# A change to a kernel

A Trainium2 kernel in raw Bass. Each change is traced through the code before it is run; then its result is given, and at the end why.

## The inputs

The reference program's inputs, by name, type and shape:

~~~text
L0_attn_x: float32 [4, 2048, 256]
L0_attn_rkv_w: float32 [1536, 256]
L0_attn_out_w: float32 [256, 512]
L0_attn_time_decay: float32 [256]
L0_attn_time_first: float32 [256]
L0_attn_time_decay_rev: float32 [256]
L0_attn_time_first_rev: float32 [256]
L0_ffn_gate_w: float32 [32, 256]
L0_ffn_gate_b: float32 [32]
L0_ffn_w1: float32 [32, 257, 1024]
L0_ffn_w2: float32 [32, 1025, 256]
L1_attn_wq: float32 [256, 256]
L1_attn_wk: float32 [256, 256]
L1_attn_wv: float32 [256, 256]
L1_ffn_router_prob: float32 [4, 512, 4]
L1_ffn_norm_w: float32 [256]
L1_ffn_norm_b: float32 [256]
L1_ffn_q_w: float32 [256, 256]
L1_ffn_q_b: float32 [256]
L1_ffn_k_w: float32 [256, 256]
L1_ffn_k_b: float32 [256]
L1_ffn_v_w: float32 [256, 256]
L1_ffn_v_b: float32 [256]
L1_ffn_o_w: float32 [256, 256]
L1_ffn_o_b: float32 [256]
~~~

## The kernel

This version passes the check below. Parts that the changes do not touch are left out, as marked.

~~~python
from contextlib import ExitStack
import concourse.bass as bass
from concourse import mybir
F32 = mybir.dt.float32
F32R = mybir.dt.float32r
ALU = mybir.AluOpType
ACT = mybir.ActivationFunctionType
AX_X = mybir.AxisListType.X
P = 128
B, T, D = 4, 2048, 256
TOK = B * T
GT = 512
J = GT // P
NG = TOK // GT
CC = D // P
EPS = 1e-5
def wait(eng, sem, value, step=None):
    if isinstance(value, int):
        if value > 0:
            eng.wait_ge(sem, value)
        return
    eng.wait_ge(sem, value)
    if step is not None:
        eng.sem_inc(step, 1)
# ... lines 25 to 37 left out
    def __init__(self, eng, sem, per_round, step=None):
        self.eng, self.sem, self.per, self.step = eng, sem, per_round, step
# ... lines 40 to 48 left out
    def link(self, ins, apart=False):
# ... lines 50 to 60 left out
    def sb(self, name, shape, dt=F32):
        return self.ctx.enter_context(self.nc.sbuf_tensor(f"{self.tag}_{name}", shape, dt))
    def ps(self, name, shape, dt=F32):
        return self.ctx.enter_context(self.nc.psum_tensor(f"{self.tag}_{name}", shape, dt))
    def sem(self, name):
        self.sems.append(self.nc.alloc_semaphore(name=f"{self.tag}_{name}"))
        return self.sems[-1]
def group(v, g):
    if isinstance(g, int):
        return v[g]
    n = len(v.shape)
    axes = " ".join("abcdef"[:n - 1])
# ... lines 73 to 78 stand in the diff
        ins = nc.vector.bn_stats(stats[:, j, :], src[:, j, :])
    ch.link(ins, apart=True)
    for j in range(J):
        ins = nc.vector.bn_aggr(mv[:, j, :], stats[:, j, :])
    ins.then_inc(var_ready, 1)
def ln_rstd(nc, ch, mv, veps, rstd, nhalf, rstd_ready):
    ch.link(nc.gpsimd.tensor_scalar(veps[:, :], mv[:, :, 1], EPS, None, ALU.add))
    nc.gpsimd.tensor_tensor(rstd[:, :], veps[:, :], nhalf[:, :], ALU.pow).then_inc(rstd_ready, 1)
def ln_apply(nc, src, mv, rstd, dst):
    for j in range(J):
        ins = nc.vector.tensor_scalar(dst[:, j, :], src[:, j, :], mv[:, j, 0:1], rstd[:, j:j + 1],
                                      ALU.subtract, ALU.mult)
    return ins
def phase_norm_x(nc, x_v, ident_d, xnT_d):
    NX = 4
    with ExitStack() as ctx:
        m = Mem(nc, ctx, "nx")
        X = [m.sb(f"X{u}", [P, J, D]) for u in range(NX)]
        XN, XT = ([m.sb(f"XN{u}", [P, J, D]) for u in range(2)], [m.sb(f"XT{u}", [P, CC, GT]) for u in range(3)])
        ST = [m.sb(f"ST{u}", [P, J, 6]) for u in range(2)]
# ... lines 99 to 101 left out
        RS = [m.sb(f"RS{u}", [P, J]) for u in range(2)]
        ident = m.sb("ident", [P, P])
        PT = [m.ps(f"PT{u}", [P, CC, GT]) for u in range(2)]
        x_ld = [m.sem(f"x_ld{u}") for u in range(NX)]
# ... lines 106 to 111 left out
        def _(sp):
            for g in range(NG):
                wait(sp, xn_done, g - NX + 1)
                sp.dma_start(X[g % NX][:, :, :], group(x_v, g)).then_inc(x_ld[g % NX], 16)
# ... lines 116 to 118 left out
        def _(pool):
            nc.gpsimd.memset(nhalf[:, :], -0.5).then_inc(half_set, 1)
            pool.wait_ge(half_set, 1)
            for g in range(NG):
                wait(pool, var, g + 1)
                nc.gpsimd.tensor_scalar(VE[g % 2][:, :], MV[g % 2][:, :, 1], EPS, None, ALU.add).then_inc(eps, 1)
                wait(pool, eps, g + 1)
                wait(pool, xn_done, g - 1)
                nc.gpsimd.tensor_tensor(RS[g % 2][:, :], VE[g % 2][:, :], nhalf[:, :], ALU.pow).then_inc(rs, 1)
# ... lines 128 to 140 left out
        def _(act):
            for g in range(NG):
# ... lines 143 to 147 left out
                act.dma_start(group(out_v, g), XT[u][:, :, :]).then_inc(t_st[u], 16)
# ... lines 149 to 151 left out
        def _(dve):
            def stats(g):
                wait(dve, x_ld[g % NX], 16 * (g // NX + 1))
# ... lines 155 to 194 left out
def phase_attention(nc, tag, H, DH, scale, qk_d, v_d, out_d, ident_d, units=None):
    N = len(units) if units else B * H
    NBLK = T // P
    W = 512
    NCH = T // W
    NQ = 3 * DH
    TWO = NQ + 2 <= 64
    HALVES = (0, 64) if TWO else (0,)
    VW = 32
    NSB = NCH * NBLK
    NPB = 36
    NBUF = 4
    NQB = NBUF if TWO else 3
# ... lines 208 to 214 stand in the diff
    MXW = 2 if TWO else 1
    NMX = NSB // MXW
    RING = 2 if TWO else 3
    SITEMS = NSB + 1 + TWO
# ... lines 219 to 229 left out
    PARTS = 2 if TWO else 1
# ... lines 231 to 237 left out
    def later(n, d):
        return not isinstance(n, int) or n + d < N
# ... lines 240 to 267 left out
    with ExitStack() as ctx:
# ... lines 269 to 279 left out
        if TWO:
            O = [m.sb(f"O{u}", [P, NBLK, DH]) for u in range(2)]
            REC = [m.sb(f"REC{u}", [P, W // P, NCH]) for u in range(2)]
            FO = [m.sb(f"FO{u}", [P, W]) for u in range(2)]
        else:
# ... lines 285 to 287 left out
            O = [m.sb(f"O{u}", [P, W]) for u in range(2)]
# ... lines 289 to 301 left out
        ostored = [m.sem(f"ostored{u}") for u in range(2)]
# ... lines 303 to 340 left out
        def _(sp):
            sp.dma_start(ident[:, :], ident_d).then_inc(const_ld, 16)
            def load_lanes(it):
                u = it % NQB
                wait(sp, av_done, NBLK * (it - NQB + 1))
                for bh, c, e, count in runs(it):
# ... lines 347 to 349 left out
                    if bh in FRESH[it] and (bh, e) == next(lane for lane in units[it] if lane[0] == bh):
                        k_at = KSLOT[bh]
                        for k, part in enumerate((0, 1, 0)):
                            sp.dma_start(KT[k_at][k * DH:(k + 1) * DH, :].bitcast(F32),
                                         qk_d[1, part][bh]).then_inc(loaded[u], 16)
                        sp.dma_start(VS[k_at][:, :, :], v_d[bh]).then_inc(loaded[u], 16)
            def load(it, s):
# ... lines 357 to 359 left out
                for h in HALVES:
                    for k, part in enumerate((0, 0, 1)):
                        sp.dma_start(QT[u][h + k * DH:h + (k + 1) * DH, :].bitcast(F32),
                                     group(qk_d[0, part], it)).then_inc(loaded[u], 16)
                    for k, part in enumerate((0, 1, 0)):
                        sp.dma_start(KT[u][h + k * DH:h + (k + 1) * DH, :].bitcast(F32),
                                     group(qk_d[1, part], it)).then_inc(loaded[u], 16)
                sp.dma_start(VS[u][:, :, :], group(v_d, it)).then_inc(loaded[u], 16)
# ... lines 368 to 371 left out
                        row = h + NQ + a
                        sp.dma_start(q_of(s)[row:row + 1, :].bitcast(F32),
                                     NMR[:, a, :].bitcast(F32)).then_inc(mrow, 16)
# ... lines 375 to 381 stand in the diff
                                 O[s % 2][c * DH:(c + 1) * DH, :]).then_inc(ostored[s % 2], 16)
            if TWO:
                for it in range(3):
# ... lines 385 to 398 left out
            def window(n, s):
                if TWO and later(n, 3):
                    load(n + 3, s + 3)
                if not TWO and later(n, NQB - 1):
# ... lines 403 to 409 left out
            for u in range(2):
                sp.wait_ge(ostored[u], 16 * NSTORE * len(range(u, N, 2)))
        @block.gpsimd
        def _(pool):
# ... lines 414 to 425 left out
            def normalise_turned(it, s):
                fo = FO[s % 2][:, :].rearrange("p (j c d) -> p j c d", j=W // P, c=NCH)
                out = O[s % 2][:, :, :].rearrange("p (c j) d -> p j c d", c=NCH)
                wait(pool, ostored[s % 2], 8 * NSTORE * it - 8 * NSTORE * (s % 2), pool_step)
                wait(pool, rec_done, it + 1, pool_step)
                nc.gpsimd.tensor_tensor(out, fo[:, :, :, 0:DH],
                                        REC[s % 2][:, :, :].to_broadcast([P, W // P, NCH, DH]),
                                        ALU.mult).then_inc(norm_done, 1)
            def add(it, i, kb):
# ... lines 435 to 445 left out
                nc.gpsimd.tensor_tensor(total[:, :, :], other, PB[:, k:k + NCH, :], ALU.add).then_inc(sum_done, 1)
# ... lines 447 to 664 left out
def phase_wkv(nc, xnT_d, wT_d, decay_d, first_d, ident_d, ycat_d):
# ... lines 666 to 669 left out
    with ExitStack() as ctx:
# ... lines 671 to 674 left out
        XT = [m.sb(f"XT{u}", [P, CC, T]) for u in range(2)]
# ... lines 676 to 687 left out
        stored, x_ld = ([m.sem(f"{q}{u}") for u in range(2)] for q in ("stored", "x_ld"))
# ... lines 689 to 805 left out
        def _(pool):
            for g in range(B * NU):
# ... lines 808 to 815 left out
                nc.gpsimd.tensor_tensor(T2[s][:, :], E2[s][:, :], V[s][:, :], ALU.mult).then_inc(pv, 1)
        @block.vector
        def _(dve):
            dve.wait_ge(const_ld, 64)
            dve.wait_ge(w_exp, 1)
            nc.vector.tensor_scalar(w[:, :], w[:, :], -1.0, None, ALU.mult).then_inc(w_ready, 1)
# ... lines 822 to 824 left out
            nc.vector.tensor_tensor(pc[:, :], w[:, :], u_[:, :], ALU.add).then_inc(w_ready, 1)
# ... lines 826 to 851 left out
            def sums(b, n):
# ... lines 853 to 855 left out
                nc.vector.tensor_tensor_scan(NUM[s][:, 1:TC + 1], E1S[s][:, :], EV[s][:, :], NUM[s][:, 0:1],
                                             ALU.mult, ALU.add).then_inc(num_done, 1)
                wait(dve, ex, 4 * g + 4)
                nc.vector.tensor_tensor_scan(DEN[s][:, 1:TC + 1], E1S[s][:, :], E2S[s][:, :], DEN[s][:, 0:1],
                                             ALU.mult, ALU.add).then_inc(den_done, 1)
                wait(dve, n_put, g - 1)
                wait(dve, num_done, g + 1)
                nc.vector.tensor_tensor(T1[s][:, :], E1[s][:, :], NUM[s][:, 0:TC], ALU.mult).then_inc(t1_done, 1)
# ... lines 864 to 866 left out
                nc.vector.tensor_tensor(PD[s][:, :], E1[s][:, :], DEN[s][:, 0:TC], ALU.mult).then_inc(t3_done, 1)
# ... lines 868 to 871 left out
            def denominator(b, n):
                s, g = n % 2, NU * b + n
                wait(dve, t3_done, g + 1)
                nc.vector.tensor_tensor(PD[s][:, :], PD[s][:, :], E2[s][:, :], ALU.add).then_inc(d_done, 1)
                wait(dve, er_min, g + 1)
                wait(dve, d_done, g + 1)
                nc.vector.scalar_tensor_tensor(out=PD[s][:, :], in0=ER[s][:, :], scalar=1.0, in1=PD[s][:, :],
                                               op0=ALU.add, op1=ALU.mult).then_inc(p_done, 1)
            def result(b, n):
# ... lines 881 to 885 left out
                nc.vector.tensor_tensor(timed(Y[s][:, :], dr), NP[:, :], G[s][:, :], ALU.mult).then_inc(y_done, 1)
# ... lines 887 to 902 left out
EXPERTS = 32
HEADS1, DH1 = 16, 16
HEADS2, DH2 = 8, 32
def phase_gate(nc, y_d, ow_d, x_d, xnew_d, xn_d, ident_d, gw_d, gb_d, lg_d):
    E4 = T // GT
    NGR = B * E4
    NX, NC = 3, 2 * CC
    tag = "r2"
    with ExitStack() as ctx:
        m = Mem(nc, ctx, tag)
        A = [m.sb(f"A{u}", [P, NC, GT]) for u in range(2)]
        X = [m.sb(f"X{u}", [P, J, D]) for u in range(NX)]
        XN = [m.sb(f"XN{u}", [P, J, D]) for u in range(2)]
        XT = [m.sb(f"XT{u}", [P, CC, GT]) for u in range(2)]
        LG = [m.sb(f"LG{u}", [EXPERTS, GT]) for u in range(2)]
        OW, OC = (m.sb(q, [P, NC, D]) for q in ("OW", "OC"))
        OST = m.sb("OST", [P, NC, 6])
        OMV = m.sb("OMV", [P, NC, 2])
        ST0, ST1 = (m.sb(q, [P, J, 6]) for q in ("ST0", "ST1"))
        MV0, MV1 = (m.sb(q, [P, J, 2]) for q in ("MV0", "MV1"))
        VE0, VE1, RS0, RS1, nhalf = (m.sb(q, [P, J]) for q in ("VE0", "VE1", "RS0", "RS1", "nhalf"))
# ... lines 924 to 926 left out
        PA = [m.ps(f"PA{u}", [P, J, D]) for u in range(2)]
        PT = m.ps("PT", [P, CC, GT])
        PG = m.ps("PG", [EXPERTS, GT])
        const_ld, ow_ld, half_set, o_stat, o_var, o_cent, a_done, stat0, stat1, var0, var1, eps0, eps1, rs0, rs1 = (
            m.sem(n) for n in ("const_ld", "ow_ld", "half_set", "o_stat", "o_var", "o_cent", "a_done", "stat0",
# ... lines 932 to 934 left out
        x_ld, x_st = ([m.sem(f"{n}{u}") for u in range(NX)] for n in ("x_ld", "x_st"))
        a_ld, n_st, l_st = ([m.sem(f"{n}{u}") for u in range(2)] for n in ("a_ld", "n_st", "l_st"))
        block = ctx.enter_context(nc.Block())
        @block.sync
        def _(sp):
            def load_a(g):
                wait(sp, a_done, g - 1)
                sp.dma_start(A[g % 2][:, :, :], group(y_d.rearrange("q p (g t) -> g p q t", t=GT), g))\
                    .then_inc(a_ld[g % 2], 16)
            def load_x(g):
                u = g % NX
                wait(sp, xn_done, g - NX + 1)
                wait(sp, x_st[u], 16 * (g // NX))
# ... lines 948 to 957 stand in the diff
                sp.dma_start(lg_d[b][:, e * GT:(e + 1) * GT], LG[g % 2][:, :]).then_inc(l_st[g % 2], 16)
            sp.dma_start(OW[:, :, :], ow_d.rearrange("(q p) n -> p q n", p=P)).then_inc(ow_ld, 16)
            load_a(0)
# ... lines 961 to 978 left out
            for u in range(NX):
                sp.wait_ge(x_st[u], 16 * len(range(u, NGR, NX)))
            for u in range(2):
                sp.wait_ge(n_st[u], 8 * NGR)
                sp.wait_ge(l_st[u], 8 * NGR)
        @block.gpsimd
        def _(pool):
            nc.gpsimd.memset(nhalf[:, :], -0.5).then_inc(half_set, 1)
            pool.wait_ge(half_set, 1)
            def scale0(g):
                wait(pool, var0, g + 1)
                nc.gpsimd.tensor_scalar(VE0[:, :], MV0[:, :, 1], EPS, None, ALU.add).then_inc(eps0, 1)
                wait(pool, eps0, g + 1)
                nc.gpsimd.tensor_tensor(RS0[:, :], VE0[:, :], nhalf[:, :], ALU.pow).then_inc(rs0, 1)
            def scale1(g):
                wait(pool, var1, g + 1)
                nc.gpsimd.tensor_scalar(VE1[:, :], MV1[:, :, 1], EPS, None, ALU.add).then_inc(eps1, 1)
# ... lines 996 to 1003 left out
        def _(pe):
            def source(g):
                u = g % 2
                wait(pe, a_ld[u], 16 * (g // 2 + 1))
# ... lines 1008 to 1012 left out
                ins.then_inc(a_done, 1)
# ... lines 1014 to 1042 left out
        def _(act):
# ... lines 1044 to 1051 left out
            def take_logits(g):
                wait(act, gated, g + 1)
                wait(act, l_st[g % 2], 16 * (g // 2))
                nc.scalar.activation(LG[g % 2][:, :], PG[:, :], ACT.Identity, bias=GB[:, 0:1]).then_inc(logits, 1)
# ... lines 1056 to 1062 left out
        def _(dve):
            def stats_a(g):
                wait(dve, a_done, g + 1)
# ... lines 1066 to 1072 left out
            def add(g):
                u = g % NX
                wait(dve, rs0, g + 1)
                wait(dve, x_ld[u], 16 * (g // NX + 1))
# ... lines 1077 to 1090 left out
            def normed(g):
                wait(dve, rs1, g + 1)
                wait(dve, turned, g - 1)
                wait(dve, n_st[g % 2], 16 * (g // 2))
# ... lines 1095 to 1099 left out
            for q in range(NC):
                ins = nc.vector.bn_stats(OST[:, q, :], OW[:, q, :])
# ... lines 1102 to 1111 left out
            for g in range(NGR):
                add(g)
# ... lines 1114 to 1117 left out
def phase_sliced(nc, ao_d, x_d, xnew_d, scales, ident_d, w_d, bias_d, nw_d, nb_d, qk_d, v_d):
    E4 = T // GT
    NGR = B * E4
    H, DH = HEADS2, DH2
    NX = 3
# ... lines 1123 to 1129 stand in the diff
        ST0, ST1 = (m.sb(q, [P, J, 6]) for q in ("ST0", "ST1"))
        MV0, MV1 = (m.sb(q, [P, J, 2]) for q in ("MV0", "MV1"))
        VE0, RS0 = (m.sb(q, [P, J]) for q in ("VE0", "RS0"))
        VE1 = m.sb("VE1", [P, 2, J])
# ... lines 1134 to 1137 left out
        NW, NB = (m.sb(q, [P, CC]) for q in ("NW", "NB"))
# ... lines 1139 to 1141 left out
        BCE = m.sb("BCE", [P, E4, 2 * CC])
        BVE = m.sb("BVE", [P, E4, D])
        HI = [m.sb(f"HI{u}", [P, 4, GT], F32R) for u in range(2)]
        LO = [m.sb(f"LO{u}", [P, 4, GT], F32R) for u in range(2)]
        VB = [m.sb(f"VB{u}", [P, H, J, DH]) for u in range(2)]
        PT = m.ps("PT", [P, CC, GT])
        PO = [m.ps(f"PO{a}", [P, CC, GT]) for a in range(2)]
# ... lines 1149 to 1155 left out
        a_ld, x_ld = ([m.sem(f"{n}{u}") for u in range(NX)] for n in ("a_ld", "x_ld"))
        xs_st, l_st = ([m.sem(f"{n}{u}") for u in range(2)] for n in ("xs_st", "l_st"))
# ... lines 1158 to 1162 left out
        def so_far(g, q):
            return sum(len(parts(i)) for i in range(g)) + parts(g).index(q) + 1 if g >= 0 else 0
        @block.sync
        def _(sp):
# ... lines 1167 to 1182 stand in the diff
                qk = qk_d.rearrange("a l (b h) d t -> b a l (h d) t", b=B)[b]
                for a in range(2):
                    cs, k = (CC, P) if a else (len(rows(e)), rows(e)[0])
                    wait(sp, lo_done, so_far(g, CC * a + cs - 1))
                    for part, tile in enumerate((HI, LO)):
                        out = qk[a, part].rearrange("(c p) t -> p c t", p=P)
                        sp.dma_start(out[0:k, 0:cs, e * GT:(e + 1) * GT],
                                     tile[u][0:k, CC * a:CC * a + cs, :].bitcast(F32)).then_inc(l_st[u], 16)
# ... lines 1191 to 1196 left out
            with nc.allow_non_contiguous_dma(reason="columns of features"):
                sp.dma_start(BC[:, :], bias_d[0:2].rearrange("a (c p) -> p (a c)", p=P)).then_inc(const_ld, 16)
                sp.dma_start(NW[:, :], nw_d.rearrange("(c p) -> p c", p=P)).then_inc(const_ld, 16)
                sp.dma_start(NB[:, :], nb_d.rearrange("(c p) -> p c", p=P)).then_inc(const_ld, 16)
# ... lines 1201 to 1209 left out
            for u in range(2):
                sp.wait_ge(xs_st[u], 8 * NGR)
                sp.wait_ge(l_st[u], 40 * NGR)
        @block.gpsimd
        def _(pool):
            nc.gpsimd.memset(nhalf[:, :, :], -0.5).then_inc(half_set, 1)
            pool.wait_ge(half_set, 1)
            def scale0(g):
                wait(pool, var0, g + 1)
                nc.gpsimd.tensor_scalar(VE0[:, :], MV0[:, :, 1], EPS, None, ALU.add).then_inc(eps0, 1)
                wait(pool, eps0, g + 1)
                nc.gpsimd.tensor_tensor(RS0[:, :], VE0[:, :], nhalf[:, 0, :], ALU.pow).then_inc(rs0, 1)
            def scale1(g):
                wait(pool, var1, g + 1)
                nc.gpsimd.tensor_scalar(VE1[:, 0, :], MV1[:, :, 1], 1.0 + EPS, EPS * EPS, ALU.mult,
                                        ALU.add).then_inc(eps1, 1)
                nc.gpsimd.tensor_scalar(VE1[:, 1, :], MV1[:, :, 1], EPS, None, ALU.add).then_inc(eps1, 1)
# ... lines 1227 to 1281 left out
        def _(act):
            def shifted(g):
# ... lines 1284 to 1286 left out
                wait(act, xs_st[u], 16 * (g // 2))
                for j in range(J):
                    ins = nc.scalar.activation(XS[u][:, j, :], X[g % NX][:, j, :], ACT.Identity,
                                               bias=NB0[u][:, j:j + 1])
# ... lines 1291 to 1295 left out
            def high(g):
                e, u = g % E4, g % 2
                wait(act, l_st[u], 80 * (g // 2))
                for a in range(2):
                    wait(act, proj, 2 * g + a + 1)
                    for c in range(CC if a else len(rows(e))):
                        q = a * CC + c
                        nc.scalar.activation(HI[u][:, q, :], PO[a][:, c, :], ACT.Identity,
                                             bias=BCE[:, e, q:q + 1]).then_inc(hi_done, 1)
# ... lines 1305 to 1307 left out
                copy_turned(g)
                high(g)
        @block.vector
        def _(dve):
# ... lines 1312 to 1318 stand in the diff
                    ins = nc.vector.bn_aggr(MV0[:, j, :], ST0[:, j, :])
                ins.then_inc(var0, 1)
            def add(g):
                u = g % NX
# ... lines 1323 to 1331 stand in the diff
                                               op0=ALU.mult, op1=ALU.mult).then_inc(nb0_done, 1)
            def stats_x(g):
                wait(dve, x_sum, g + 1)
                for j in range(J):
                    ins = nc.vector.bn_stats(ST1[:, j, :], X[g % NX][:, j, :])
# ... lines 1337 to 1341 left out
            def inner(g):
# ... lines 1343 to 1345 left out
                for j in range(J):
                    ins = nc.vector.tensor_scalar(XI[u][:, j, :], X[g % NX][:, j, :], MV1[:, j, 0:1],
                                                  scales[:, g, 0, j:j + 1], ALU.subtract, ALU.mult)
# ... lines 1349 to 1358 left out
            def values(g):
# ... lines 1360 to 1362 left out
                nc.vector.tensor_tensor(VB[u][:, :, :, :], PV[:, :, :].rearrange("p j (h d) -> p h j d", d=DH),
                                        bv, ALU.add).then_inc(v_done, 1)
            stats_a(0)
            dve.wait_ge(const_ld, 16 * 6)
            for c in range(CC):
                nc.vector.tensor_copy(NBB[:, c, :], NB[:, c:c + 1].to_broadcast([P, P])).then_inc(nb_wide, 1)
            for c in range(CC):
                nc.vector.tensor_scalar(WS[:, c, :], WQ[:, c, :], NW[:, c:c + 1], None, ALU.mult).then_inc(w_scaled, 1)
            for g in range(NGR):
# ... lines 1372 to 1376 left out
                if g == 0:
                    dve.wait_ge(b_put, 1)
                    nc.vector.tensor_tensor(BCE[:, :, :],
                                            PO[0][:, 0, 0:E4 * 2 * CC].rearrange("p (e q) -> p e q", q=2 * CC),
                                            BC[:, :].unsqueeze(1).to_broadcast([P, E4, 2 * CC]),
                                            ALU.add).then_inc(b_done, 1)
                    nc.vector.tensor_tensor(BVE[:, :, :], PV[:, :, :],
                                            BV[:, :].unsqueeze(1).to_broadcast([P, E4, D]), ALU.add).then_inc(b_done, 1)
# ... lines 1385 to 1390 left out
def phase_rope(nc, routed_d, eo_d, x_d, xnew_d, ident_d, w_d, rope_d, qk_d, v_d):
    E4 = T // GT
    NGR = B * E4
    H, DH = HEADS1, DH1
    VW = 32
    NX = 3
    NBK = T // P
    tag = "r4"
    with ExitStack() as ctx:
        m = Mem(nc, ctx, tag)
        A = [m.sb(f"A{u}", [EXPERTS, GT]) for u in range(NX)]
        X = [m.sb(f"X{u}", [P, J, D]) for u in range(NX)]
        XT = [m.sb(f"XT{u}", [P, CC, GT]) for u in range(2)]
        O, OC = (m.sb(q, [EXPERTS, B, D]) for q in ("O", "OC"))
        OST = m.sb("OST", [EXPERTS, B, 6])
        OMV = m.sb("OMV", [EXPERTS, B, 2])
        ST0, ST1 = (m.sb(q, [P, J, 6]) for q in ("ST0", "ST1"))
        MV0, MV1 = (m.sb(q, [P, J, 2]) for q in ("MV0", "MV1"))
        VE0, VE1, RS0 = (m.sb(q, [P, J]) for q in ("VE0", "VE1", "RS0"))
# ... lines 1410 to 1420 left out
        LO = [m.sb(f"LO{u}", [P, 4, GT], F32R) for u in range(2)]
        VB = [m.sb(f"VB{u}", [P, H, J, VW]) for u in range(2)]
        PA = m.ps("PA", [P, J, D])
        PT = m.ps("PT", [P, CC, GT])
        QK = [m.ps(f"QK{u}", [P, 2 * D]) for u in range(2)]
        PV = m.ps("PV", [P, 2, D])
        PQ = m.ps("PQ", [P, GT])
# ... lines 1428 to 1430 left out
        a_done, stat0, stat1, var0, var1, eps0, eps1, rs0, rs1, x_sum, turned, xt, half_turned = (m.sem(n) for n in (
            "a_done", "stat0", "stat1", "var0", "var1", "eps0", "eps1", "rs0", "rs1", "x_sum", "turned", "xt",
# ... lines 1433 to 1435 left out
        a_ld, x_ld, x_st = ([m.sem(f"{n}{u}") for u in range(NX)] for n in ("a_ld", "x_ld", "x_st"))
# ... lines 1437 to 1439 left out
        def _(sp):
            def load(g):
                b, e = divmod(g, E4)
                u = g % NX
                wait(sp, a_done, g - NX + 1)
                sp.dma_start(A[u][:, :], routed_d[b][:, e * GT:(e + 1) * GT]).then_inc(a_ld[u], 16)
# ... lines 1446 to 1455 stand in the diff
                wait(sp, v_done, 2 * g + 2)
                out = v_d.rearrange("(b h) p n w -> b p h n w", b=B)[b]
                sp.dma_start(out[:, :, e * J:(e + 1) * J, :], VB[u][:, :, :, :]).then_inc(l_st[u], 16)
                qk = qk_d.rearrange("a l (b h) d t -> b a l (h d) t", b=B)[b]
                for a in range(2):
                    wait(sp, split_done, 4 * g + 2 * a + 2)
                    for part, tile in enumerate((HI, LO)):
                        out = qk[a, part].rearrange("(c p) t -> p c t", p=P)
                        sp.dma_start(out[:, :, e * GT:(e + 1) * GT],
                                     tile[u][:, 2 * a:2 * a + 2, :].bitcast(F32)).then_inc(l_st[u], 16)
            sp.dma_start(O[:, :, :], eo_d.rearrange("b e d -> e b d")).then_inc(o_ld, 16)
# ... lines 1467 to 1479 left out
            for u in range(NX):
                sp.wait_ge(x_st[u], 16 * len(range(u, NGR, NX)))
# ... lines 1482 to 1484 left out
        def _(pool):
# ... lines 1486 to 1495 left out
            def scale0(g):
                wait(pool, var0, g + 1)
                nc.gpsimd.tensor_scalar(VE0[:, :], MV0[:, :, 1], EPS, None, ALU.add).then_inc(eps0, 1)
                wait(pool, eps0, g + 1)
                nc.gpsimd.tensor_tensor(RS0[:, :], VE0[:, :], nhalf[:, :], ALU.pow).then_inc(rs0, 1)
            def scale1(g):
                wait(pool, var1, g + 1)
                nc.gpsimd.tensor_scalar(VE1[:, :], MV1[:, :, 1], EPS, None, ALU.add).then_inc(eps1, 1)
# ... lines 1504 to 1532 left out
        def _(pe):
            def source(g):
                u = g % NX
                wait(pe, a_ld[u], 16 * (g // NX + 1))
# ... lines 1537 to 1540 left out
                ins.then_inc(a_done, 1)
# ... lines 1542 to 1641 left out
        def _(dve):
            def stats_a(g):
                wait(dve, a_done, g + 1)
# ... lines 1645 to 1651 left out
            def add(g):
                u = g % NX
                wait(dve, rs0, g + 1)
                wait(dve, x_ld[u], 16 * (g // NX + 1))
# ... lines 1656 to 1668 left out
            def rope(g, j):
# ... lines 1670 to 1675 left out
                nc.vector.scalar_tensor_tensor(out=ts, in0=qk[:, :, :, ::-1], scalar=RS1[u][:, j:j + 1], in1=sin,
                                               op0=ALU.mult, op1=ALU.mult).then_inc(crossed, 1)
                wait(dve, crossed, n + 1)
                nc.vector.scalar_tensor_tensor(out=qk, in0=qk, scalar=RS1[u][:, j:j + 1], in1=cos,
                                               op0=ALU.mult, op1=ALU.mult).then_inc(direct, 1)
# ... lines 1681 to 1683 left out
                nc.vector.tensor_tensor(QR[u][:, j, :], QK[j % 2][:, :], TS[j % 2][:, :], ALU.add).then_inc(roped, 1)
# ... lines 1685 to 1706 left out
            for r in range(2):
                nc.vector.tensor_copy(COS[:, :, :, r], ROPE[:, :, 0, 1, :]).then_inc(tables, 1)
                nc.vector.tensor_scalar(SIN[:, :, :, r], ROPE[:, :, 1, 1, :], 2.0 * r - 1.0, None,
                                        ALU.mult).then_inc(tables, 1)
# ... lines 1711 to 1721 left out
def phase_experts(nc, lg_d, xn_d, w1_d, w2_d, pick_d, ident_d, w_d, o_d):
    HID = 1024
    NB, HC = T // P, HID // P
# ... lines 1725 to 1727 left out
    NX = 3
    PAIRS = NB // 2
    with ExitStack() as ctx:
# ... lines 1731 to 1733 left out
        RP = m.sb("RP", [BE, T])
        nmax, total, rtotal = (m.sb(n, [BE, 1]) for n in ("nmax", "total", "rtotal"))
        WTS = m.sb("WTS", [P, NB, BE])
        XB = [m.sb(f"XB{u}", [P, B, 2, D]) for u in range(NX)]
# ... lines 1738 to 1754 left out
        const_ld, lg_ld, nmax_done, zeroed, exp_done, soft, w_done, w_st, wt_put, wt_got = (m.sem(n) for n in (
            "const_ld", "lg_ld", "nmax_done", "zeroed", "exp_done", "soft", "w_done", "w_st", "wt_put", "wt_got"))
        xb_used, ms_done, ms_turned, mts_done, me_done, pk_done, h_put, h_got, t_put, t_got, o_put, o_got, o_st = (
            m.sem(n) for n in ("xb_used", "ms_done", "ms_turned", "mts_done", "me_done", "pk_done", "h_put", "h_got",
# ... lines 1759 to 1765 stand in the diff
        @block.sync
        def _(sp):
            def load(g):
                u = g % 2
# ... lines 1770 to 1786 left out
            for k in range(4):
                sp.dma_start(o_d.rearrange("b (g k) d -> k b g d", k=4)[k],
                             OS[32 * k:32 * k + B, :, :]).then_inc(o_st, 16)
            sp.wait_ge(w_st, 16)
            sp.wait_ge(o_st, 64)
# ... lines 1792 to 1799 left out
        def _(dve):
# ... lines 1801 to 1805 left out
            nc.vector.tensor_scalar(LG[:, :], LG[:, :], rtotal[:, 0:1], None, ALU.mult).then_inc(soft, 1)
# ... lines 1807 to 1843 left out
                result(g)
        @block.scalar
        def _(act):
# ... lines 1847 to 1853 stand in the diff
            nc.scalar.activation(LG[:, :], LG[:, :], ACT.Exp, bias=nmax[:, 0:1],
                                 accum_out=total[:, 0:1]).then_inc(exp_done, 1)
            for i in range(NX, PAIRS):
# ... lines 1857 to 1862 left out
        def _(pe):
            pe.wait_ge(const_ld, 64)
            pe.wait_ge(w_done, 1)
            for n in range(NB // HC):
# ... lines 1867 to 1871 left out
            pe.wait_ge(wt_got, NB // HC)
            for i in range(PAIRS):
                wait(pe, x_ld[i % NX], 16 * B * (i // NX + 1))
# ... lines 1875 to 1918 left out
                    hidden(g + 1)
                turn(g)
                out(g)
# ... lines 1922 to 1934 stand in the diff
        MV = [m.sb(f"MV{u}", [P, J, 2]) for u in range(2)]
        VE = [m.sb(f"VE{u}", [P, J]) for u in range(2)]
        nhalf = m.sb("nhalf", [P, J])
        RS, NB = ([m.sb(f"{q}{u}", [P, J]) for u in range(2)] for q in ("RS", "NB"))
        PA = [m.ps(f"PA{u}", [P, J, D]) for u in range(2)]
        ow_ld, ob_ld, half_set, a_done, biased, z_done, rest_done, stat, var, eps, rs, y_done, nb_done, xo_done = (
# ... lines 1941 to 1947 stand in the diff
        @block.sync
        def _(sp):
            def load_a(g):
                b, e = divmod(g, E4)
# ... lines 1952 to 1963 stand in the diff
            load_x(0)
            load_a(1)
            load_x(1)
            load_x(2)
# ... lines 1968 to 1972 left out
        def _(pool):
            nc.gpsimd.memset(nhalf[:, :], -0.5).then_inc(half_set, 1)
            pool.wait_ge(half_set, 1)
            for g in range(NGR):
                wait(pool, var, g + 1)
                nc.gpsimd.tensor_scalar(VE[g % 2][:, :], MV[g % 2][:, :, 1], EPS, None, ALU.add).then_inc(eps, 1)
                wait(pool, eps, g + 1)
                wait(pool, nb_done, g - 1)
                nc.gpsimd.tensor_tensor(RS[g % 2][:, :], VE[g % 2][:, :], nhalf[:, :], ALU.pow).then_inc(rs, 1)
        @block.tensor
        def _(pe):
# ... lines 1984 to 1995 stand in the diff
        def _(act):
            def rest(g):
                e, u = g % E4, g % 2
# ... lines 1999 to 2018 stand in the diff
            for u in range(2):
                act.wait_ge(o_st[u], 8 * NGR)
        @block.vector
        def _(dve):
            def add(g):
                u, mm = g % 2, D >> g % E4
                if g == 0:
                    dve.wait_ge(ob_ld, 16)
                wait(dve, a_done, g + 1)
                nc.vector.tensor_tensor(PA[u][:, :, 0:mm], PA[u][:, :, 0:mm],
# ... lines 2029 to 2037 stand in the diff
            def stats(g):
# ... lines 2039 to 2045 stand in the diff
                    ins = nc.vector.bn_aggr(MV[g % 2][:, j, :], ST[g % 2][:, j, :])
                ins.then_inc(var, 1)
            def result(g):
                u = g % 2
                wait(dve, rs, g + 1)
                nc.vector.scalar_tensor_tensor(out=NB[u][:, :], in0=MV[u][:, :, 0], scalar=-1.0, in1=RS[u][:, :],
# ... lines 2052 to 2058 stand in the diff
            stats(0)
            for g in range(NGR):
                if g + 1 < NGR:
                    add(g + 1)
                    stats(g + 1)
                result(g)
def sandwich(nc, d, out_d):
    def dram(name, shape):
        return nc.dram_tensor(name, shape, F32, kind="Internal").ap()
    xnT = dram("xnT", [CC, P, TOK])
    ycat = dram("ycat", [2 * CC, P, TOK])
    x1, xn2, x2, x3 = (dram(n, [TOK, D]) for n in ("x1", "xn2", "x2", "x3"))
    logits, routed = (dram(n, [B, EXPERTS, T]) for n in ("logits", "routed"))
# ... lines 2072 to 2078 stand in the diff
    ident = d["ident"]
    with nc.sbuf_tensor("scales", [P, NG, 2, J], F32) as scales:
        phase_norm_x(nc, tokens(d["x"]), ident, xnT)
        phase_wkv(nc, xnT, d["rkv_w"], d["decay"], d["first"], ident, ycat)
# ... lines 2083 to 2085 left out
        phase_attention(nc, "at1", HEADS1, DH1, DH1 ** -0.5, qk1, v1, ao1, ident)
        phase_sliced(nc, ao1, x2, x3, scales, ident, d["wqkv2"], d["bias2"], d["norm_w"], d["norm_b"], qk2, v2)
        phase_attention(nc, "at2", HEADS2, DH2, D ** -0.5, qk2, v2, ao2, ident, units=sliced_units())
        phase_final(nc, ao2, d["o_w"], d["o_b"], scales, x3, out_d)
def kernel(**inputs):
# ... lines 2091 to 2094 left out
    def columns(name):
        return _np.stack([a[name], a[name + "_rev"]]).reshape(2 * CC, P).T
# ... lines 2097 to 2099 left out
    freq = (1.0 / 10000.0 ** (_np.arange(0, DH1, 2, dtype=_np.float32) / DH1)).astype(_np.float32)
    angle = _np.outer(_np.arange(T, dtype=_np.float32), freq)
    rope = _np.stack([_np.cos(angle), _np.sin(angle)], 1)
    rope = _np.stack([rope * DH1 ** -0.5, rope], 2).reshape(T // P, P, 2, 2, DH1 // 2)
# ... lines 2104 to 2131 left out
    out_d = nc.dram_tensor("out_0", (TOK, D), F32, kind="ExternalOutput").ap()
# ... lines 2133 to 2135 left out
~~~

## The check

Each version is built for the chip and then run in the instruction-level simulator with its race detector on. The run must end, and the outputs must be finite and agree with the reference within bounds. A version can fail by a data race, a semaphore race, a deadlock, NaN or inf, wrong values, a read of memory that it has not written, or a refusal by the build. The simulator fills memory that was never written with NaN and refuses most reads of bytes that still belong to an earlier tile.

## Change 1, to the kernel above

~~~diff
--- before.py
+++ after.py
@@ -73,6 +73,8 @@
     return v[bass.ds(g, 1)].rearrange(f"o {axes} -> (o a) {' '.join('abcdef'[1:n - 1])}")
 def tokens(ap):
     return ap.rearrange("(g j p) n -> g p j n", j=J, p=P)
+def held(ap):
+    return ap.rearrange("(g p j) n -> g p j n", j=J, p=P)
 LN_LINKS = 2
 def ln_stats(nc, ch, src, stats, mv, var_ready):
     for j in range(J):
@@ -208,7 +210,7 @@
     NKB = NBUF if TWO else 7
     KSLOT, FRESH = ({}, []) if TWO else held_slots(units, NQB, NKB)
     NSR = 3
-    UNR = 12 if TWO else N
+    UNR = N
     LOOPS = max(N // UNR - 2, 0)
     GROUPS = () if TWO else ((0, 4), (4, 8), (8, 10), (10, 14), (14, 16))
     NADD = NBLK - len(GROUPS)
@@ -375,7 +377,7 @@
             def store(it, s):
                 wait(sp, norm_done, it + 1, sp_step)
                 if TWO:
-                    sp.dma_start(group(out_d, it), O[s % 2][:, :, :]).then_inc(ostored[s % 2], 16)
+                    sp.dma_start(out_d[it // H][:, :, it % H * DH:(it % H + 1) * DH], O[s % 2][:, :, :]).then_inc(ostored[s % 2], 16)
                     return
                 for c, (bh, e) in enumerate(units[it]):
                     sp.dma_start(out_d[bh][:, e * W:(e + 1) * W],
@@ -948,10 +950,10 @@
                 sp.dma_start(X[u][:, :, :], group(tokens(x_d), g)).then_inc(x_ld[u], 16)
             def store(g):
                 wait(sp, x_sum, g + 1)
-                sp.dma_start(group(tokens(xnew_d), g), X[g % NX][:, :, :]).then_inc(x_st[g % NX], 16)
+                sp.dma_start(group(held(xnew_d), g), X[g % NX][:, :, :]).then_inc(x_st[g % NX], 16)
             def store_normed(g):
                 wait(sp, xn_done, g + 1)
-                sp.dma_start(group(tokens(xn_d), g), XN[g % 2][:, :, :]).then_inc(n_st[g % 2], 16)
+                sp.dma_start(group(held(xn_d), g), XN[g % 2][:, :, :]).then_inc(n_st[g % 2], 16)
             def store_logits(g):
                 b, e = divmod(g, E4)
                 wait(sp, logits, g + 1)
@@ -1123,7 +1125,7 @@
     tag = "r6"
     with ExitStack() as ctx:
         m = Mem(nc, ctx, tag)
-        A = [m.sb(f"A{u}", [P, HEADS1, J, DH1]) for u in range(NX)]
+        A = [m.sb(f"A{u}", [P, J, D]) for u in range(NX)]
         X = [m.sb(f"X{u}", [P, J, D]) for u in range(NX)]
         XS, XI = ([m.sb(f"{q}{u}", [P, J, D]) for u in range(2)] for q in ("XS", "XI"))
         XT = [m.sb(f"XT{u}", [P, CC, GT]) for u in range(2)]
@@ -1167,16 +1169,15 @@
             def load(g):
                 b, e = divmod(g, E4)
                 u = g % NX
-                ab = ao_d.rearrange("(b h) p n d -> b p h n d", b=B)[b]
                 wait(sp, x_sum, g - NX + 1)
-                sp.dma_start(A[u][:, :, :, :], ab[:, :, e * J:(e + 1) * J, :]).then_inc(a_ld[u], 16)
+                sp.dma_start(A[u][:, :, :], ao_d[b][:, e * J:(e + 1) * J, :]).then_inc(a_ld[u], 16)
                 wait(sp, xi_done, g - NX + 1)
                 wait(sp, xs_done, g - NX + 1)
-                sp.dma_start(X[u][:, :, :], group(tokens(x_d), g)).then_inc(x_ld[u], 16)
+                sp.dma_start(X[u][:, :, :], group(held(x_d), g)).then_inc(x_ld[u], 16)
             def store(g):
                 u = g % 2
                 wait(sp, xs_done, g + 1)
-                sp.dma_start(group(tokens(xnew_d), g), XS[u][:, :, :]).then_inc(xs_st[u], 16)
+                sp.dma_start(group(held(xnew_d), g), XS[u][:, :, :]).then_inc(xs_st[u], 16)
             def store_qkv(g):
                 b, e = divmod(g, E4)
                 u = g % 2
@@ -1312,7 +1313,7 @@
             def stats_a(g):
                 wait(dve, a_ld[g % NX], 16 * (g // NX + 1))
                 for j in range(J):
-                    ins = nc.vector.bn_stats(ST0[:, j, :], A[g % NX][:, :, j, :])
+                    ins = nc.vector.bn_stats(ST0[:, j, :], A[g % NX][:, j, :])
                 ins.then_inc(stat0, 1)
                 wait(dve, stat0, g + 1)
                 for j in range(J):
@@ -1323,9 +1324,8 @@
                 wait(dve, rs0, g + 1)
                 wait(dve, x_ld[u], 16 * (g // NX + 1))
                 for j in range(J):
-                    x = X[u][:, j, :].rearrange("p (h d) -> p h d", d=DH1)
-                    ins = nc.vector.scalar_tensor_tensor(out=x, in0=A[u][:, :, j, :], scalar=RS0[:, j:j + 1],
-                                                         in1=x, op0=ALU.mult, op1=ALU.add)
+                    ins = nc.vector.scalar_tensor_tensor(out=X[u][:, j, :], in0=A[u][:, j, :], scalar=RS0[:, j:j + 1],
+                                                         in1=X[u][:, j, :], op0=ALU.mult, op1=ALU.add)
                 ins.then_inc(x_sum, 1)
                 wait(dve, xs_done, g - 1)
                 nc.vector.scalar_tensor_tensor(out=NB0[g % 2][:, :], in0=MV0[:, :, 0], scalar=-1.0, in1=RS0[:, :],
@@ -1446,10 +1446,10 @@
                 wait(sp, turned, g - NX + 1)
                 wait(sp, stat1, g - NX + 1)
                 wait(sp, x_st[u], 16 * (g // NX))
-                sp.dma_start(X[u][:, :, :], group(tokens(x_d), g)).then_inc(x_ld[u], 16)
+                sp.dma_start(X[u][:, :, :], group(held(x_d), g)).then_inc(x_ld[u], 16)
             def store(g):
                 wait(sp, x_sum, g + 1)
-                sp.dma_start(group(tokens(xnew_d), g), X[g % NX][:, :, :]).then_inc(x_st[g % NX], 16)
+                sp.dma_start(group(held(xnew_d), g), X[g % NX][:, :, :]).then_inc(x_st[g % NX], 16)
             def store_qkv(g):
                 b, e = divmod(g, E4)
                 u = g % 2
@@ -1759,7 +1759,7 @@
                                "t_put", "t_got", "o_put", "o_got", "o_st"))
         w1_ld, w2_ld = ([m.sem(f"{n}{u}") for u in range(2)] for n in ("w1_ld", "w2_ld"))
         x_ld = [m.sem(f"x_ld{u}") for u in range(NX)]
-        xb_v = xn_d.rearrange("(b m i p) d -> m p b i d", b=B, i=2, p=P)
+        xb_v = xn_d.rearrange("(b q p h i) d -> q h p b i d", b=B, p=P, h=J // 2, i=2)
         w1_v = w1_d[:, 0:D, :].rearrange("(g k) (c p) n -> g p k c n", k=4, p=P)
         w2_v = w2_d[:, 0:HID, :].rearrange("(g k) (c p) n -> g p k c n", k=4, p=P)
         block = ctx.enter_context(nc.Block())
@@ -1847,7 +1847,7 @@
             def load_x(i):
                 wait(act, xb_used, i - NX + 1)
                 for b in range(B):
-                    act.dma_start(XB[i % NX][:, b, :, :], xb_v[i][:, b]).then_inc(x_ld[i % NX], 16)
+                    act.dma_start(XB[i % NX][:, b, :, :], xb_v[i // 2][i % 2][:, b]).then_inc(x_ld[i % NX], 16)
             for i in range(NX):
                 load_x(i)
             act.wait_ge(nmax_done, 1)
@@ -1922,13 +1922,14 @@
 def phase_final(nc, ao_d, ow_d, ob_d, scales, x_d, out_d):
     E4 = T // GT
     NGR = B * E4
-    NX = 4
+    NX, NZ = 4, 3
     tag = "fin"
     with ExitStack() as ctx:
         m = Mem(nc, ctx, tag)
-        AT = [m.sb(f"AT{u}", [P, CC, GT]) for u in range(2)]
+        AT = [m.sb(f"AT{u}", [P, CC, GT]) for u in range(3)]
         X = [m.sb(f"X{u}", [P, J, D]) for u in range(NX)]
-        Z, XO = ([m.sb(f"{q}{u}", [P, J, D]) for u in range(2)] for q in ("Z", "XO"))
+        Z = [m.sb(f"Z{u}", [P, J, D]) for u in range(NZ)]
+        XO = [m.sb(f"XO{u}", [P, J, D]) for u in range(2)]
         OW = m.sb("OW", [P, CC, D])
         OB = m.sb("OB", [P, D])
         ST = [m.sb(f"ST{u}", [P, J, 6]) for u in range(2)]
@@ -1941,7 +1942,8 @@
             m.sem(n) for n in ("ow_ld", "ob_ld", "half_set", "a_done", "biased", "z_done", "rest_done", "stat", "var",
                                "eps", "rs", "y_done", "nb_done", "xo_done"))
         x_ld = [m.sem(f"x_ld{u}") for u in range(NX)]
-        a_ld, o_st = ([m.sem(f"{n}{u}") for u in range(2)] for n in ("a_ld", "o_st"))
+        a_ld = [m.sem(f"a_ld{u}") for u in range(3)]
+        o_st = [m.sem(f"o_st{u}") for u in range(2)]
         block = ctx.enter_context(nc.Block())
         def chunks(e):
             return [(c, min(P, (D >> e) - c * P)) for c in range(CC) if (D >> e) > c * P]
@@ -1952,12 +1954,12 @@
                 ab = ao_d.rearrange("(b c h) d t -> b (h d) c t", b=B, c=CC)[b]
                 cs = chunks(e)
                 k = cs[0][1]
-                wait(sp, a_done, g - 1)
-                sp.dma_start(AT[g % 2][0:k, 0:len(cs), :],
-                             ab[0:k, 0:len(cs), e * GT:(e + 1) * GT]).then_inc(a_ld[g % 2], 16)
+                wait(sp, a_done, g - 2)
+                sp.dma_start(AT[g % 3][0:k, 0:len(cs), :],
+                             ab[0:k, 0:len(cs), e * GT:(e + 1) * GT]).then_inc(a_ld[g % 3], 16)
             def load_x(g):
                 wait(sp, y_done, g - NX + 1)
-                sp.dma_start(X[g % NX][:, :, :], group(tokens(x_d), g)).then_inc(x_ld[g % NX], 16)
+                sp.dma_start(X[g % NX][:, :, :], group(held(x_d), g)).then_inc(x_ld[g % NX], 16)
             sp.dma_start(OW[:, :, :], ow_d.rearrange("(c p) n -> p c n", p=P)).then_inc(ow_ld, 16)
             load_a(0)
             sp.dma_start(OB[:, :], ob_d.partition_broadcast(P)).then_inc(ob_ld, 16)
@@ -1984,12 +1986,12 @@
             pe.wait_ge(ow_ld, 16)
             for g in range(NGR):
                 e, u = g % E4, g % 2
-                wait(pe, a_ld[u], 16 * (g // 2 + 1))
+                wait(pe, a_ld[g % 3], 16 * (g // 3 + 1))
                 wait(pe, z_done, g - 1)
                 for j in range(J):
                     cs = chunks(e)
                     for c, k in cs:
-                        ins = nc.tensor.matmul(PA[u][:, j, 0:D >> e], AT[u][0:k, c, j * P:(j + 1) * P],
+                        ins = nc.tensor.matmul(PA[u][:, j, 0:D >> e], AT[g % 3][0:k, c, j * P:(j + 1) * P],
                                                OW[0:k, c, 0:D >> e], start=(c == 0), stop=(c == len(cs) - 1))
                 ins.then_inc(a_done, 1)
         @block.scalar
@@ -1999,20 +2001,21 @@
                 if e == 0:
                     return
                 wait(act, x_ld[g % NX], 16 * (g // NX + 1))
-                wait(act, xo_done, g - 1)
-                for j in range(J):
-                    ins = nc.scalar.activation(Z[u][:, j, D >> e:D], X[g % NX][:, j, D >> e:D], ACT.Identity,
+                wait(act, xo_done, g - NZ + 1)
+                for j in range(J):
+                    ins = nc.scalar.activation(Z[g % NZ][:, j, D >> e:D], X[g % NX][:, j, D >> e:D], ACT.Identity,
                                                scale=scales[:, g, 1, j:j + 1])
                 ins.then_inc(rest_done, 1)
+            rest(1)
             for g in range(NGR):
                 u = g % 2
-                if g + 1 < NGR:
-                    rest(g + 1)
+                if g + 2 < NGR:
+                    rest(g + 2)
                 wait(act, y_done, g + 1)
                 wait(act, nb_done, g + 1)
                 wait(act, o_st[u], 16 * (g // 2))
                 for j in range(J):
-                    ins = nc.scalar.activation(XO[u][:, j, :], Z[u][:, j, :], ACT.Identity, bias=NB[u][:, j:j + 1])
+                    ins = nc.scalar.activation(XO[u][:, j, :], Z[g % NZ][:, j, :], ACT.Identity, bias=NB[u][:, j:j + 1])
                 ins.then_inc(xo_done, 1)
                 wait(act, xo_done, g + 1)
                 act.dma_start(group(tokens(out_d), g), XO[u][:, :, :]).then_inc(o_st[u], 16)
@@ -2029,9 +2032,9 @@
                                         OB[:, 0:mm].unsqueeze(1).to_broadcast([P, J, mm]), ALU.add).then_inc(biased, 1)
                 wait(dve, biased, g + 1)
                 wait(dve, x_ld[g % NX], 16 * (g // NX + 1))
-                wait(dve, xo_done, g - 1)
-                for j in range(J):
-                    ins = nc.vector.scalar_tensor_tensor(out=Z[u][:, j, 0:mm], in0=X[g % NX][:, j, 0:mm],
+                wait(dve, xo_done, g - NZ + 1)
+                for j in range(J):
+                    ins = nc.vector.scalar_tensor_tensor(out=Z[g % NZ][:, j, 0:mm], in0=X[g % NX][:, j, 0:mm],
                                                          scalar=scales[:, g, 1, j:j + 1], in1=PA[u][:, j, 0:mm],
                                                          op0=ALU.mult, op1=ALU.add)
                 ins.then_inc(z_done, 1)
@@ -2039,7 +2042,7 @@
                 wait(dve, z_done, g + 1)
                 wait(dve, rest_done, g - g // E4)
                 for j in range(J):
-                    ins = nc.vector.bn_stats(ST[g % 2][:, j, :], Z[g % 2][:, j, :])
+                    ins = nc.vector.bn_stats(ST[g % 2][:, j, :], Z[g % NZ][:, j, :])
                 ins.then_inc(stat, 1)
                 wait(dve, stat, g + 1)
                 for j in range(J):
@@ -2052,7 +2055,7 @@
                                                op0=ALU.mult, op1=ALU.mult).then_inc(nb_done, 1)
                 wait(dve, stat, g + 1)
                 for j in range(J):
-                    ins = nc.vector.scalar_tensor_tensor(out=Z[u][:, j, :], in0=Z[u][:, j, :], scalar=RS[u][:, j:j + 1],
+                    ins = nc.vector.scalar_tensor_tensor(out=Z[g % NZ][:, j, :], in0=Z[g % NZ][:, j, :], scalar=RS[u][:, j:j + 1],
                                                          in1=X[g % NX][:, j, :], op0=ALU.mult, op1=ALU.add)
                 ins.then_inc(y_done, 1)
             add(0)
@@ -2072,7 +2075,7 @@
     expert_out = dram("expert_out", [B, EXPERTS, D])
     qk1 = dram("qk1", [2, 2, B * HEADS1, DH1, T])
     v1 = dram("v1", [B * HEADS1, P, T // P, 32])
-    ao1 = dram("ao1", [B * HEADS1, P, T // P, DH1])
+    ao1 = dram("ao1", [B, P, T // P, D])
     qk2 = dram("qk2", [2, 2, B * HEADS2, DH2, T])
     v2 = dram("v2", [B * HEADS2, P, T // P, 32])
     ao2 = dram("ao2", [B * HEADS2, DH2, T])
~~~

### Trace

**Step 1. Inventory, in the diff's order.**
- New `held(ap)`: DRAM row = g*512 + p*4 + j. `tokens` has g*512 + j*128 + p.
- Attention: `UNR = N` in both modes.
- Attention `store`, TWO mode: destination becomes a column slice of a [B, P, 16, 256] tensor.
- Gate: x1 and xn2 are stored through `held`.
- Sliced: `A` becomes [P, J, D]. Its load, `bn_stats` and `add` follow. x2 is loaded and x3 stored through `held`.
- Rope: x1 is loaded and x2 stored through `held`.
- Experts: new `xb_v` and a new index in `load_x`.
- Final: AT goes 2 to 3 slots, Z goes 2 to 3 (`NZ = 3`), `a_ld` becomes three semaphores. x3 is loaded through `held`. `rest` runs two groups ahead. The waits on `a_done` and `xo_done` change.
- `ao1` is [B, P, T//P, D].

**Step 2. Do the row layouts agree?** Gate loads x with `tokens`, so X[p, j] is token 512g+128j+p, and it stores to row 512g+4p+j. Rope reads that row back into [p, j], so the tile still holds the same token. x2 passes from rope to sliced, and x3 from sliced to final, by the same pair. The final output uses `tokens(out_d)` from XO[p, j], which restores true token order. The call lines for gate, experts and rope are left out; the printed signatures fit this routing.

**Step 3. Experts view.** `(b q p h i)` with p=128, h=2, i=2 gives q=4 and row 2048b+512q+4p+2h+i. That is j = 2h+i, so it holds token 512q+256h+128i+p. The old view at m had token 256m+128i+p. With m = 2q+h the two are equal, and `xb_v[i // 2][i % 2]` takes exactly that pair. For PAIRS = 8, m=0 gives (0,0), m=5 gives (2,1), m=7 gives (3,1). The slice `[:, b]` is [128, 2, 256], the shape of `XB[..][:, b, :, :]`. Closed.

**Step 4. ao1.** H=16, DH=16, N=64. `out_d[it // H][:, :, it % H * DH:...]` is [128,16,16], the shape of O. For it=0 it is b 0, columns 0..15; it=37 is b 2, columns 80..95; it=63 is b 3, columns 240..255. Heads land in disjoint columns. The expression needs an integer `it`; `UNR = 64` gives LOOPS = max(1-2, 0) = 0, which makes no dynamic loop. Sliced reads `ao_d[b][:, e*J:(e+1)*J, :]`, [128,4,256], with feature h*16+d as before. `bn_stats` over 256 elements and `scalar_tensor_tensor` over [P,256] are plain VectorE operands in SBUF. The unroll driver is left out; the other mode already used UNR = N.

**Step 5. AT ring in final.** `load_a(g)` waits `a_done >= g-2`: the slot's last reader is matmul group g-3, and count g-2 covers it. g=3 waits 1, g=8 waits 6, g=15 waits 13. PE waits `a_ld[g % 3] >= 16*(g//3+1)`: g=0 16, g=3 32, g=15 slot 0 at 96. Each slot has one load in flight, since the reuse wait follows a matmul that waited for the earlier load. Closed.

**Step 6. Z ring.** Both `rest(g)` and `add(g)` wait `xo_done >= g-2`, which covers xo(g-3), the last reader of Z[g % 3]. `rest(1)` runs before the loop and rest(g+2) inside it, so groups 1..15 each come once; e=0 returns. The `rest_done` count for g is g - g//4: g=1 1, g=5 4, g=15 12. Correct.

**Step 7. Can the earlier `rest` deadlock?** At ACT trip g, rest(g+2) needs `xo_done >= g`, already produced by trips 0..g-1, and X of g+2. Its load waits `y_done >= g-1`, that is y(g-2), which needs nothing later on ACT. SP prints loads of x 0, 1, 2 up front; its steady loop is left out. No cycle shows in printed lines.

**Step 8. What else did the removed `xo_done >= g-1` protect?** It also guarded NB, which still has two slots. `result(g)` writes `out=NB[u]` with only `wait(dve, rs, g + 1)` before it, and ACT reads `bias=NB[u][:, j:j + 1]` in xo(g). So write g must follow xo(g-2), count g-1.
The DVE order is add(g+1), stats(g+1), result(g). add(g+1) now waits `xo_done >= (g+1)-2 = g-1`. For g=2 that is 1, covering xo(0). For g=8 it is 7, covering xo(6). For g=14, add(15) waits 13, covering xo(12). These are ordered, by the add that runs one group ahead.

**Step 9. The last trip.** At g=15, `if g + 1 < NGR` is false, so no add(16) runs. result(15) writes NB[1], last read by xo(13), and needs count 14. The latest DVE wait on `xo_done` is add(15)'s, value 13, which covers xo(12) only. The old add(15) waited 14.

Does another path close it? stats(15) waits `rest_done >= 12`, so rest(15) is complete. But ACT issues rest(15) at trip 13, before xo(13), so this says nothing of xo(13). `rs >= 16` comes from Pool, which waits `var` and `nb_done >= 14`, both DVE increments. `a_done` comes from PE, which waits `a_ld` and `z_done`; `x_ld` for 15 waits `y_done >= 12`. None follows xo(13). xo(13) itself waits `y_done` 14, `nb_done` 14 and `o_st[1]` 96, and can be held back by that store while DVE proceeds. The Trainium skill's overview page says engines run in parallel and synchronize only through semaphores, so ACT's read of NB[1] and DVE's write of it are unordered.

**Step 10. Remaining places.** XO is guarded by `o_st[u]`, and PA by `z_done >= g-1`; both unchanged. RS is rewritten after `nb_done`, with stats(g) behind result(g-2) on DVE, as before. Z and AT grow by 4 KiB each in a phase of about 50 KiB, so space is no matter.

**Step 11. Weighing.** Layouts, counts and shapes agree, and no deadlock appears. The one fault is structural: DVE's write of NB[1] in result(15) against ACT's bias read in xo(13), left open because the relaxed wait relied on a following add that the last trip lacks. A race detector should report it even if the timing happens to give right values. The forecast is a data race.

Verdict before the run: it fails with a data race (chance of passing: 6 in 100).

### Result

The version failed with a data race.

~~~text
RaceCondition: Single-core race (core 0)
WRITE(fin_NB1) without proper synchronization with prior op READ(fin_NB1) which is Activation instruction #6220, but this WRITE is only synchronized with Activation instructions through #6219.
Prior Instruction I-68543 : ACT Activation wait:S[fin_o_st1]>=96 out=[dt.float32@fin_XO1_set:[[1024, 128], [1, 256]]] in=[dt.float32@fin_Z1_set:[[1024, 128], [1, 256]], dt.float32@fin_NB1_set:[[4, 128], [1, 1]], 1, 0] func=ActivationFunctionType.Identity 
Current Instruction I-68994 : DVE TensorScalarPtr wait:S[fin_rs]>=16 out=[dt.float32@fin_NB1_set:[[4, 128], [1, 4]]] in=[dt.float32@fin_MV1_set:[[8, 128], [2, 4]], -1, dt.float32@fin_RS1_set:[[4, 128], [1, 4]]] op0=AluOpType.mult reverse0=False op1=AluOpType.mult reverse1=False apply_transpose=False is_tensor_scalar_addr=False is_scalar_tensor_tensor=True is_tensor_tensor_scan=False negate_second_output=False  update:S[fin_nb_done]++1
~~~

## Trying a fix

Step 9 found this. The write waiting `S[fin_rs]>=16` is `result(15)`'s; the read, with `fin_Z1`, `fin_NB1` and `fin_o_st1>=96`, is xo(13)'s. The looser wait in `add` set it off. `result` can itself wait for xo(g-2), which its write needs because NB still has two slots.

~~~diff
--- before.py
+++ after.py
@@ -2052,4 +2052,5 @@
                 u = g % 2
                 wait(dve, rs, g + 1)
+                wait(dve, xo_done, g - 1)
                 nc.vector.scalar_tensor_tensor(out=NB[u][:, :], in0=MV[u][:, :, 0], scalar=-1.0, in1=RS[u][:, :],
                                                op0=ALU.mult, op1=ALU.mult).then_inc(nb_done, 1)
~~~

At g=15 the new wait asks for 14, which counts xo(13); for g up to 14 `add(g + 1)` already asked for g-1, so only the last trip gains an ordering. xo(13) needs `y_done` and `nb_done` at 14, both from `result(13)`, and earlier stores, so no cycle arises. No space is added. The remaining risk is the final comparison of values, which the race may have kept from being reached. Chance of passing: 92 in 100.

The patched version passed the check.

The run confirms that the added wait satisfies the check and that the values agree; the patched version was not run on a chip. The patch cures the fault with the one ordering that was missing. It gives up the overlap of the last write of NB with the output activations of group 13, and keeps every part of the change. No other printed place needs the same wait.

## Why change 1 failed

The rule, from the Trainium skill's architecture page, is that engines run in parallel and synchronize only through semaphores. Before the change, `add(15)` asked for `xo_done >= 14`, so it also kept the write of NB[1] in `result(15)` behind xo(13). A chip is exposed too: if the store wait holds ACT back, DVE may overwrite the bias of group 13 (not run).

The trace in hindsight. Step 9 decided it, and its recount holds: `add(15)` waits for 13, the write needs 14, and the old wait gave 14. Its remark that `rest(15)` precedes xo(13) on ACT fits the boundary in the message, though the message does not name that instruction.

Step 7 rested on SP's left-out steady loop, step 4 on the left-out unroll driver, and step 2 on left-out call lines. The patched version passes with all of these unchanged, which settles those doubts for the simulator.

To carry over. When a wait is relaxed, for instance because one buffer's ring is deepened, list every other buffer that the old wait also protected, and recount each over all trips, the last included, where a call running one group ahead no longer happens.
